# A change to a kernel

A Trainium2 kernel in raw Bass. Each change is traced through the code before it is run; then its result is given, and at the end why.

## The inputs

From the reference program:

~~~python
kernel_name = 'mk_xattn_ffn_d1_seqx_r4_89e812'
~~~

The reference program's inputs, by name, type and shape:

~~~text
x: float32 [4, 512, 512]
ctx_512: float32 [4, 512, 128]
L0_xattn_Wq: float32 [128, 128]
L0_xattn_Wk: float32 [128, 128]
L0_xattn_gamma_raw: float32 []
L0_ffn_router_w: float32 [512, 32]
L0_ffn_router_bias: float32 [32]
L0_ffn_w_gate: float32 [32, 512, 256]
L0_ffn_w_up: float32 [32, 512, 256]
L0_ffn_w_down: float32 [32, 256, 512]
L0_ffn_sw_gate: float32 [512, 512]
L0_ffn_sw_up: float32 [512, 512]
L0_ffn_sw_down: float32 [512, 512]
~~~

## The kernel

This version passes the check below. Parts that the changes do not touch are left out, as marked.

~~~python
from contextlib import ExitStack
import numpy as np
import concourse.bass as bass
from concourse import mybir
F32 = mybir.dt.float32
F16 = mybir.dt.float16
ALU = mybir.AluOpType
I32 = mybir.dt.int32
ACT = mybir.ActivationFunctionType
AX = mybir.AxisListType
P = 128
HEADS = 4
# ... lines 13 to 22 left out
class Chain:
    def __init__(self, engine, sem, base=0):
        self.engine, self.sem, self.base, self.n = engine, sem, base, 0
    def done(self, instruction):
        self.n += 1
        instruction.then_inc(self.sem, 1)
    def settle(self):
        self.engine.wait_ge(self.sem, self.base + self.n)
    def step(self, instruction):
        self.done(instruction)
        self.settle()
def xattn_moe_kernel(nc, x, ctx_in, Wq, Wk, gamma_raw, router_w, router_bias, w_gate, w_up, w_down,
                     sw_gate, sw_up, sw_down, out):
    B, N, H = x.shape
    D = ctx_in.shape[2]
    E, _, I = w_gate.shape
    SI = sw_gate.shape[1]
    RT = N // P
    KC = H // P
    IC = I // P
    TT = B * RT
# ... lines 44 to 48 left out
    SKIP = 8
    LAST_SKIP = PLAIN + (LEAST + E - 1 - PLAIN) // SKIP * SKIP
    NT = LAST_SKIP + SKIP + 2
    XG = 4
    YS = 4
    assert PLAIN % XG == SKIP % XG + 2
# ... lines 55 to 62 left out
    assert D == P and N == 512 and H == 512 and IC == 2
    with ExitStack() as stack:
        def sb(name, shape, dt=F32):
            return stack.enter_context(nc.sbuf_tensor(name, shape, dt))
        def sem(name):
            return stack.enter_context(nc.semaphore(name))
        bank = [stack.enter_context(nc.psum_tensor(f"bank{i}", [P, 512], F32)) for i in range(8)]
        xT16 = sb("xT16", [P, 2, KC, TT * P], F16)
        route = sb("route", [P, TT, E])
        acc = sb("acc", [P, TT, H])
        before = sb("before", [P, P])
        ones = sb("ones", [P, P])
        slot_base = sb("slot_base", [P, E], I32)
        slot_basef = sb("slot_basef", [P, E])
        row_id = sb("row_id", [P, TT], I32)
        row_idf = sb("row_idf", [P, TT])
        trash = sb("trash", [P, 1], I32)
        trashf = sb("trashf", [P, 1])
        tile_no = sb("tile_no", [P, NT], I32)
        tile_nof = sb("tile_nof", [P, NT])
        j_of = sb("j_of", [P, 1], I32)
        j_off = sb("j_off", [P, 1])
        expand = sb("expand", [E, TT * E])
        chosen = sb("chosen", [P, TT, E])
# ... lines 87 to 93 stand in the diff
            "wT_ready wT_copied ctxT_ready hT_ready qk_ready qk_copied sim_ready sim_copied gamma_ready "
# ... lines 95 to 106 stand in the diff
        def gu_slot(n, part, piece):
            if isinstance(n, int):
                return gu16[:, n % WS, part, 2 * piece:2 * piece + 2, :].rearrange("p k n -> p (k n)")
            return gu16[:, bass.ds(n % WS, 1), part, 2 * piece:2 * piece + 2, :].rearrange("p a k n -> p (a k n)")
        def dn_slot(n, part):
            if isinstance(n, int):
# ... lines 113 to 115 left out
        def stage_gu(n, piece):
            if isinstance(n, int):
# ... lines 118 to 120 left out
        def stage_dn(n):
            if isinstance(n, int):
                return (stage["first_dn"][:, :, :] if n == 0 else stage["dn"][:, n % 2]).rearrange("p k h -> p (k h)")
            return stage["dn"][:, bass.ds(n % 2, 1)].rearrange("p s k h -> p (s k h)")
        def load(sp, n, parity, g, u, d):
            done = n * (16 * PIECES) - 16 * PIECES
            if not (isinstance(n, int) and n < 3):
                sp.wait_ge(S["weights_low"], done)
            if not (isinstance(n, int) and n < 2):
                sp.wait_ge(S["weights_loaded"], done)
            gu, dn = (stage["first_gu"], stage["first_dn"]) if isinstance(n, int) and n == 0 else (stage["gu"][:, parity], stage["dn"][:, parity])
            arrived = S["first_loaded"] if isinstance(n, int) and n == 0 else S["weights_loaded"]
            sp.dma_start(gu[:, :, 0, :], g.rearrange("(k p) i -> p k i", p=P)).then_inc(arrived, 16)
            sp.dma_start(gu[:, :, 1, :], u.rearrange("(k p) i -> p k i", p=P)).then_inc(arrived, 16)
            sp.dma_start(dn[:, :, :], d.rearrange("(k p) h -> p k h", p=P)).then_inc(arrived, 16)
        def convert_high(act, n):
            if isinstance(n, int) and n == 0:
# ... lines 138 to 143 left out
        def convert_low(dve, n):
            for piece in range(2):
                dve.wait_ge(S["weights_high"], PIECES * n + (piece + 1))
                nc.vector.scalar_tensor_tensor(gu_slot(n, 1, piece), stage_gu(n, piece), W_SCALE, gu_slot(n, 0, piece),
                                               ALU.mult, ALU.subtract).then_inc(S["weights_low"], 16)
            dve.wait_ge(S["weights_high"], PIECES * n + PIECES)
            nc.vector.scalar_tensor_tensor(dn_slot(n, 1), stage_dn(n), W_SCALE, dn_slot(n, 0),
                                           ALU.mult, ALU.subtract).then_inc(S["weights_low"], 16)
        phase = stack.enter_context(ExitStack())
        def sb(name, shape, dt=F32):
            return phase.enter_context(nc.sbuf_tensor(name, shape, dt))
        stage["first_gu"] = sb("first_gu", [P, KC, 2, I])
        stage["first_dn"] = sb("first_dn", [P, IC, H])
        zeros = sb("zeros", [P, H])
        w_qk = sb("w_qk", [P, 2, D])
        w_qkT = sb("w_qkT", [P, 2, D])
        gcol = sb("gcol", [P, 4])
        rw = sb("rw", [P, KC, E])
# ... lines 162 to 168 stand in the diff
        sim = sb("sim", [P, RT, N])
        adj = sb("adj", [P, RT, N])
        under = tmp = sb("under", [P, RT, N])
        xT32 = under[:, :, :].rearrange("p i (k t) -> p i k t", k=KC)
# ... lines 173 to 178 stand in the diff
        ve = sb("ve", [P, 2, RT])
        sd = sb("sd", [P, 2, RT])
# ... lines 181 to 183 left out
        coefA = sb("coefA", [P, RT])
        coefB = sb("coefB", [P, RT])
# ... lines 186 to 196 left out
        one_to_8i = sb("one_to_8i", [P, 8], I32)
# ... lines 198 to 201 left out
        missed_i = sb("missed_i", [1, 1], I32)
# ... lines 203 to 216 left out
        wsel = sb("wsel", [P, RT, E])
        wsum = sb("wsum", [P, RT])
# ... lines 219 to 226 stand in the diff
                for i, w in enumerate((Wq, Wk)):
                    sp.dma_start(w_qk[:, i, :], w).then_inc(S["small_loaded"], 16)
# ... lines 229 to 236 stand in the diff
                for b in range(B):
                    if b >= 1:
                        sp.wait_ge(S["ctxT_ready"], b)
                    sp.dma_start(ctx_sb[:, :, :], ctx_in[b].rearrange("(i p) d -> p i d", p=P)).then_inc(S["ctx_loaded"], 16)
                    if b >= 1:
                        sp.wait_ge(S["base_ready"], b * RT)
                    sp.dma_start(x_sb[:, :, :], x[b].rearrange("(i p) h -> p i h", p=P)).then_inc(S["x_loaded"], 16)
                    if b >= 1:
                        store_rows(sp, b - 1)
                load(sp, 0, 0, sw_gate[:, 0:I], sw_up[:, 0:I], sw_down[0:I, :])
                store_rows(sp, B - 1)
                sp.wait_ge(S["rows_stored"], 16 * (B + 1))
                sp.wait_ge(S["zeroed"], 16 * 3)
            @block.gpsimd
            def _(pool):
                nc.gpsimd.memset(ident[:, :], 0.0).then_inc(S["ident_zero"], 1)
                pool.wait_ge(S["ident_zero"], 1)
# ... lines 254 to 259 stand in the diff
                ch = Chain(pool, S["const_step"])
                ch.done(nc.gpsimd.memset(ones[:, :], 1.0))
                ch.done(nc.gpsimd.memset(before[:, :], 1.0))
                ch.done(nc.gpsimd.memset(expand[:, :], 1.0))
                ch.done(nc.gpsimd.iota(slot_base[:, :], [[TT * P, E]], base=1, channel_multiplier=0))
                ch.done(nc.gpsimd.iota(row_id[:, :], [[P, TT]], base=1, channel_multiplier=1))
                ch.done(nc.gpsimd.iota(trash[:, :], [[0, 1]], base=TT * P + 1, channel_multiplier=1))
                ch.done(nc.gpsimd.iota(tile_no[:, :], [[1, NT]], base=0, channel_multiplier=0))
                ch.done(nc.gpsimd.iota(j_of[:, :], [[0, 1]], base=0, channel_multiplier=1))
                ch.settle()
                ch.done(nc.gpsimd.affine_select(out=before[:, :], in_=before[:, :], compare_op=ALU.is_ge, fill=0.0, base=-1,
                                         pattern=[[1, P]], channel_multiplier=-1))
                ch.step(nc.gpsimd.affine_select(out=expand[:, :], in_=expand[:, :], compare_op=ALU.is_ge, fill=0.0, base=0,
                                         pattern=[[1, TT * E]], channel_multiplier=-TT))
                nc.gpsimd.affine_select(out=expand[:, :], in_=expand[:, :], compare_op=ALU.is_ge, fill=0.0, base=TT - 1,
                                 pattern=[[-1, TT * E]], channel_multiplier=TT).then_inc(S["pool_consts"], 1)
# ... lines 276 to 286 stand in the diff
                pe.wait_ge(S["small_loaded"], 5 * 16)
                for i in range(2):
                    nc.tensor.transpose(bank[1][:, i * D:(i + 1) * D], w_qk[:, i, :], ident[:, :]).then_inc(S["wT_ready"], 1)
                pe.wait_ge(S["wT_copied"], 1)
                def queries_keys(b):
                    pe.wait_ge(S["ctx_loaded"], b * 16 + 16)
                    for i in range(RT):
                        t = nc.tensor.transpose(bank[0][:, i * P:(i + 1) * P], ctx_sb[:, i, :], ident[:, :])
                    t.then_inc(S["ctxT_ready"], 1)
                    pe.wait_ge(S["hT_ready"], b + 1)
                    if b >= 2:
                        pe.wait_ge(S["xT32_ready"], RT * (b - 1))
                    for i in range(2):
                        nc.tensor.matmul(bank[1 + i][:, :], w_qkT[:, i, :], hT[:, :], start=True, stop=True).then_inc(S["qk_ready"], 1)
                def similarities(b):
                    pe.wait_ge(S["qk_copied"], 2 * b + 2)
                    for i in range(RT):
                        if b >= 1:
                            pe.wait_ge(S["adjT_used"], RT * (b - 1) + i + 1)
# ... lines 306 to 312 stand in the diff
                    pe.wait_ge(S["few_ready"], b + 1)
                    nc.tensor.matmul(bank[7][0:1, P:P + RT], ones_col[:, :], few[:, :], start=True, stop=True).then_inc(S["few_summed"], 1)
                    pe.wait_ge(S["sim_copied"], RT * b + RT)
                    pe.wait_ge(S["adj_ready"], RT * b + RT)
                    for i in range(RT):
                        for j in range(RT):
                            t = nc.tensor.transpose(bank[3 + i][:, j * P:(j + 1) * P], adj[:, j, i * P:(i + 1) * P], ident[:, :])
# ... lines 320 to 322 left out
                    pe.wait_ge(S["xn_ready"], b + 1)
                    for i in range(RT):
                        if i >= 2:
                            pe.wait_ge(S["xT32_ready"], RT * b + i - 1)
                        for k in range(KC):
                            t = nc.tensor.transpose(bank[1 + i % 2][:, k * P:(k + 1) * P], xn[:, i, k * P:(k + 1) * P], ident[:, :])
                        t.then_inc(S["xnT_ready"], 1)
                    if b >= 1:
                        pe.wait_ge(S["scores_ready"], b)
                    for i in range(RT):
                        pe.wait_ge(S["xT32_ready"], RT * b + i + 1)
                        for k in range(KC):
                            t = nc.tensor.matmul(bank[7][:, i * E:(i + 1) * E], xT32[:, i, k, :], rw[:, k, :],
                                                 start=(k == 0), stop=(k == KC - 1))
                    t.then_inc(S["logits_ready"], 1)
            @block.scalar
            def _(act):
                act.wait_ge(S["small_loaded"], 5 * 16)
                nc.scalar.activation(gcol[:, 1:2], gcol[:, 0:1], ACT.Sigmoid).then_inc(S["gamma_ready"], 1)
# ... lines 342 to 344 left out
                def queries_keys(b):
                    act.wait_ge(S["ctxT_ready"], b + 1)
                    nc.scalar.copy(hT[:, :], bank[0][:, :]).then_inc(S["hT_ready"], 1)
                    for i, t in enumerate((qT, kT)):
                        act.wait_ge(S["qk_ready"], 2 * b + i + 1)
                        nc.scalar.copy(t[:, :], bank[1 + i][:, :]).then_inc(S["qk_copied"], 1)
# ... lines 351 to 364 left out
                for b in range(B):
# ... lines 366 to 373 left out
                    else:
                        convert_high(act, 0)
# ... lines 376 to 381 stand in the diff
                    act.wait_ge(S["logits_ready"], b + 1)
                    nc.scalar.activation(scores[:, :, :], bank[7][:, 0:RT * E].rearrange("p (i e) -> p i e", e=E),
                                         ACT.Sigmoid).then_inc(S["scores_ready"], 1)
# ... lines 385 to 387 left out
            def _(dve):
                dve.wait_ge(S["wT_ready"], 2)
                nc.vector.tensor_copy(w_qkT[:, :, :], bank[1][:, 0:2 * D].rearrange("p (a d) -> p a d", a=2)).then_inc(S["wT_copied"], 1)
                dve.wait_ge(S["gamma_ready"], 1)
# ... lines 392 to 398 stand in the diff
                    v.tensor_scalar(ve[:, :, :], mv[:, :, :, 1], EPS, None, ALU.add).then_inc(S["var_ready"], 1)
                def inverse_std(nth):
# ... lines 401 to 403 left out
                    ch.step(v.tensor_tensor(nt[:, :], rs[:, :], rs[:, :], ALU.mult))
                    ch.step(v.tensor_tensor(nt2[:, :], nt[:, :], ve[:, 0, :], ALU.mult))
                    ch.step(v.tensor_scalar(nt[:, :], nt2[:, :], -0.5, 1.5, ALU.mult, ALU.add))
                    ch.step(v.tensor_tensor(rs[:, :], rs[:, :], nt[:, :], ALU.mult))
                def x_stats(b, tiles):
                    dve.wait_ge(S["x_loaded"], b * 16 + 16)
                    for i in tiles:
                        ch.done(v.bn_stats(x_st6[:, i, :], x_sb[:, i, :]))
# ... lines 412 to 421 left out
                def coefficients(b):
                    inverse_std(2 * b + 1)
                    ch.step(v.tensor_scalar(nt[:, :], rs[:, :], gcol[:, 2:3], None, ALU.mult))
                    ch.done(v.tensor_scalar(coefA[:, :], nt[:, :], 1.0, None, ALU.add))
                    v.scalar_tensor_tensor(coefB[:, :], nt[:, :], -1.0, mv[:, 0, :, 0], ALU.mult, ALU.mult).then_inc(S["coef_ready"], 1)
                def first_guess(b):
                    ch.done(v.tensor_scalar(slope[:, 0:DVE_TILES], sd[:, 1, 0:DVE_TILES], 1.0 / (N * DENSITY), None, ALU.mult))
                    ch.done(v.tensor_scalar(slope[:, DVE_TILES:], sd[:, 1, DVE_TILES:], -0.5 / (N * DENSITY), None, ALU.mult))
                    v.scalar_tensor_tensor(mid[:, :], sd[:, 1, :], QUANTILE, mv[:, 1, :, 0], ALU.mult, ALU.add).then_inc(S["mid_ready"], 1)
                    dve.wait_ge(S["mid_ready"], b * (STEPS + 1) + 1)
                def batch(b):
                    own, acts = slice(0, DVE_TILES), slice(DVE_TILES, RT)
                    for k in range(STEPS):
# ... lines 435 to 441 left out
                        v.scalar_tensor_tensor(mid[:, :], dlt[:, :], DAMPING[k], mid[:, :], ALU.mult, ALU.add).then_inc(S["mid_ready"], 1)
# ... lines 443 to 455 left out
                    v.tensor_reduce(few[:, :], at_rank[:, :, :], AX.X, ALU.add).then_inc(S["few_ready"], 1)
                    ch.step(v.tensor_tensor(top8[:, :, :], top8[:, :, :], at_rank[:, :, :], ALU.mult))
                    ch.step(v.tensor_reduce(lo[:, :], top8[:, :, :], AX.X, ALU.add))
                    dve.wait_ge(S["few_summed"], b + 1)
                    ch.step(v.tensor_reduce(missed[:, :], bank[7][0:1, P:P + RT], AX.X, ALU.add))
                    ch.step(v.tensor_scalar(missed_i[:, :], missed[:, :], -1.0, float(N), ALU.mult, ALU.add))
                    if b + 1 < B:
                        x_stats(b + 1, range(0, RT // 2))
                    with dve.If(dve.value_load(missed_i[0:1, 0:1], min_val=0, max_val=N) > 0):
# ... lines 465 to 467 left out
                        own.step(v.tensor_tensor(rng[:, :], mx[:, :], lo[:, :], ALU.subtract))
                        own.step(v.tensor_scalar(rng[:, :], rng[:, :], 0.5, None, ALU.mult))
                        per = RT + 4
                        with dve.Fori(0, BISECTIONS) as it:
                            inner = Chain(dve, S[f"fallback{b}"], it * per + own.n)
                            inner.step(v.tensor_tensor(mid[:, :], lo[:, :], rng[:, :], ALU.add))
                            for i in range(RT):
                                inner.done(v.tensor_scalar(junk[:, i, :], sim[:, i, :], mid[:, i:i + 1], 0.0, ALU.is_ge, ALU.add,
                                                           accum_out=cnt[:, i:i + 1]))
                            inner.settle()
                            inner.step(v.scalar_tensor_tensor(dlt[:, :], cnt[:, :], KEEP - 0.5, rng[:, :], ALU.is_ge, ALU.mult))
                            inner.done(v.tensor_tensor(lo[:, :], lo[:, :], dlt[:, :], ALU.add))
                            inner.step(v.tensor_scalar(rng[:, :], rng[:, :], 0.5, None, ALU.mult))
                            assert inner.n == per
                    dve.wait_ge(S["sig_ready"], b + 1)
                    for i in range(RT):
                        v.scalar_tensor_tensor(adj[:, i, :], sim[:, i, :], lo[:, i:i + 1], adj[:, i, :],
                                               ALU.is_ge, ALU.mult).then_inc(S["adj_ready"], 1)
# ... lines 486 to 489 left out
                    for i in range(RT):
                        dve.wait_ge(S["adjT_ready"], RT * b + i + 1)
# ... lines 492 to 498 stand in the diff
                    ch.settle()
                    for i in range(RT):
                        ch.done(v.bn_aggr(mv[:, 0, i, :], st6[:, i, :]))
                    ch.settle()
# ... lines 503 to 509 stand in the diff
                        if i < RT - 1:
                            ch.done(t)
                    t.then_inc(S["xn_ready"], 1)
                    dve.wait_ge(S["xn_ready"], b + 1)
                    if b + 1 < B:
                        x_variances(b + 1)
                    def low_part(i):
                        dve.wait_ge(S["xhi_ready"], RT * b + i + 1)
                        v.tensor_tensor(xT16[:, 1, :, columns(b, i)], xT32[:, i, :, :], xT16[:, 0, :, columns(b, i)],
                                        ALU.subtract).then_inc(S["xlo_ready"], 1)
                    for i in range(RT):
                        dve.wait_ge(S["xnT_ready"], RT * b + i + 1)
                        v.tensor_copy(xT32[:, i, :, :], bank[1 + i % 2][:, :].rearrange("p (k t) -> p k t", k=KC)).then_inc(S["xT32_ready"], 1)
# ... lines 523 to 530 left out
                    dve.wait_ge(S["scores_ready"], b + 1)
                    ch.step(v.tensor_tensor(sg[:, :, :], scores[:, :, :], bias[:, :].unsqueeze(1).to_broadcast([P, RT, E]), ALU.add))
# ... lines 533 to 541 left out
                    ch.step(v.tensor_tensor(gs[:, :, 0:GROUPS], t1[:, :, :], t2[:, :, :], ALU.add))
# ... lines 543 to 550 left out
                    for i in range(RT):
                        ch.done(v.tensor_tensor(masked[:, i, :].rearrange("p (g c) -> p g c", c=EG), sg[:, i, :].rearrange("p (g c) -> p g c", c=EG),
                                                gkeep[:, i, :].unsqueeze(2).to_broadcast([P, GROUPS, EG]), ALU.mult))
# ... lines 554 to 561 left out
                    ch.step(v.scalar_tensor_tensor(wsel[:, :, :], etaken[:, :, :], LOWEST / 2, scores[:, :, :], ALU.is_le, ALU.mult))
                    ch.step(v.tensor_reduce(wsum[:, :], wsel[:, :, :], AX.X, ALU.add))
                    ch.step(v.reciprocal(wsum[:, :], wsum[:, :]))
                    for i in range(RT):
                        t = v.tensor_scalar(route[:, b * RT + i, :], wsel[:, i, :], wsum[:, i:i + 1], ROUTED_SCALE, ALU.mult, ALU.mult)
                        if i < RT - 1:
                            ch.done(t)
                    t.then_inc(S["routed"], 1)
# ... lines 570 to 575 left out
        phase.close()
        stage["gu"] = sb("stage_gu", [P, 2, KC, 2, I])
        stage["dn"] = sb("stage_dn", [P, 2, IC, H])
# ... lines 579 to 586 stand in the diff
        key8 = sb("key8", [P, TT, TOP_EXPERTS])
        key8i = sb("key8i", [P, TT, TOP_EXPERTS], I32)
        match = sb("match", [P, RT, TOP_EXPERTS, E])
# ... lines 590 to 592 left out
        n_i = sb("n_i", [E, 1], I32)
        n_t = sb("n_t", [E, 1], I32)
# ... lines 595 to 598 left out
        onehot = sb("onehot", [P, QC, NT])
        steps = sb("steps", [E, 2, NT])
        pad = sb("pad", [P, NT])
        ids = sb("ids", [P, NT])
        ids_i = sb("ids_i", [P, NT], I32)
        wts = sb("wts", [P, NT])
        tile_info = sb("tile_info", [1, 4, NT], I32)
# ... lines 606 to 613 stand in the diff
        calls = [{OPEN[h] - 1: h + 1} for h in range(SH)]
        for more in range(1, AHEAD):
# ... lines 616 to 618 left out
        def info_of(engine, what, t):
            at = tile_info[0:1, what, t:t + 1] if isinstance(t, int) else tile_info[0:1, what, bass.ds(t, 1)]
            return engine.value_load(at, min_val=0, max_val=(E - 1, 1, 1, 16 * NT)[what])
        def three(out_ap, stationary, moving, chunks):
            parts = [(0, 0), (0, 1), (1, 0)]
            for c in range(chunks):
                for a, w in parts:
                    last = nc.tensor.matmul(out_ap, stationary(a, c), moving(w, c), start=(c == 0 and (a, w) == parts[0]),
                                            stop=(c == chunks - 1 and (a, w) == parts[-1]))
            return last
        with nc.Block() as block:
            @block.sync
            def _(sp):
                for h in range(1, SH):
                    c = slice(h * I, (h + 1) * I)
                    load(sp, h, h % 2, sw_gate[:, c], sw_up[:, c], sw_down[c, :])
                for e in range(AHEAD):
                    load(sp, SH + e, (SH + e) % 2, w_gate[e], w_up[e], w_down[e])
                with sp.Fori(0, TT) as g:
                    sp.wait_ge(S["added"], g + ((SH - 1) * TT + 1))
                    sp.dma_start(out[bass.ds(g * P, P), :], acc[:, bass.ds(g, 1), :].rearrange("p a h -> p (a h)")).then_inc(S["out_stored"], 16)
                with sp.Fori(AHEAD, E - 1, 2) as e:
                    for i in range(2):
                        load(sp, e + (i + SH), (AHEAD + SH + i) % 2,
                             *(w[i:][bass.ds(e, 1)].rearrange("a k n -> (a k) n") for w in (w_gate, w_up, w_down)))
            @block.gpsimd
            def _(pool):
# ... lines 646 to 655 left out
                pool.wait_ge(S["tables_ready"], 1)
                pool.wait_ge(S["rows_stored"], 16 * (B + 1))
# ... lines 658 to 664 stand in the diff
                    if t > YS:
                        pool.wait_ge(S[f"rows_added{(t - 1) % YS}"], info_of(pool, 3, t))
                        pool.sem_inc(S["rows_apart"], 1)
                    elif t >= 1:
                        pool.wait_ge(S[f"rows_added{(t - 1) % YS}"], 16)
                    if t >= 2:
                        pool.wait_ge(S[f"rows_added{(t - 2) % YS}"], (t - 2) // YS * 16 + 16)
                    pool.wait_ge(S["y_ready"], t + 1)
                    g_.indirect_dma_start(out, bass.IndirectOffsetOnAxis(ap=ids_i[:, t:t + 1], axis=0), y[:, t % YS, :], None,
                                          compute_op=ALU.add).then_inc(S[f"rows_added{t % YS}"], 16)
                for t in range(XG + 1):
                    gather(t)
                pool.wait_ge(S["out_stored"], 16 * TT)
                for t in range(PLAIN - 1):
                    gather(t + XG + 1)
                    scatter(t)
                for group in range(PLAIN, LEAST + E, SKIP):
                    with pool.If(info_of(pool, 2, group) > 0):
                        for t in range(group, min(group + SKIP, LEAST + E)):
                            with pool.If(info_of(pool, 2, t) > 0):
# ... lines 685 to 692 stand in the diff
                def shared(n, s, first=False):
                    act.wait_ge(S["gu_ready"], n + 1)
                    if not first:
                        act.wait_ge(S["hid_ready"], n - 1)
                    a_.activation(silu[:, s, :], bank[GU[s]][:, 0:I], ACT.Silu, scale=1.0 / W_SCALE).then_inc(S["silu_ready"], 1)
# ... lines 698 to 700 left out
                    a_.copy(hT16[:, s, 0, :], bank[HT[s]][:, 0:I]).then_inc(S["hhi_ready"], 1)
                for h in range(SH):
# ... lines 703 to 705 left out
                            convert_high(act, calls[h][n])
                    with act.Fori(OPEN[h], TT - 1, 2) as g:
# ... lines 708 to 718 stand in the diff
                        act.wait_ge(S["tile_hid"], t - 1)
                    a_.activation(silu[:, s, :], bank[GU[s]][:, 0:I], ACT.Silu, scale=1.0 / W_SCALE).then_inc(S["tile_silu"], 1)
# ... lines 721 to 723 left out
                def hidden(t, s):
                    act.wait_ge(S["tile_hidT"], t + 1)
                    if not (isinstance(t, int) and t < 2):
                        act.wait_ge(S["tile_down"], t - 1)
                    a_.copy(hT16[:, s, 0, :], bank[HT[s]][:, 0:I]).then_inc(S["tile_hhi"], 1)
                def result(t, s, slot):
                    act.wait_ge(S["tile_down"], t + 1)
                    if not (isinstance(t, int) and t < YS):
# ... lines 732 to 743 stand in the diff
                        result(t - 1, 1 - s, (i + 1) % YS)
                for t in range(YS + 2):
                    step(t, (t + 2) % YS)
                with act.Fori(YS + 2, PLAIN - 3, YS) as t:
                    for i in range(YS):
                        step(t + i, i)
                with act.Fori(PLAIN, LAST_SKIP + 1, SKIP) as t:
                    with act.If(info_of(act, 2, t) > 0):
                        for i in range(SKIP):
                            with act.If(info_of(act, 2, t + i) > 0):
                                step(t + i, i % YS)
            @block.vector
            def _(dve):
                v = nc.vector
                ch = Chain(dve, S["dispatch_step"])
                def add_shared(n, g, s):
                    dve.wait_ge(S["down_ready"], n + 1)
                    a = acc[:, g, :] if isinstance(g, int) else acc[:, bass.ds(g, 1), :].rearrange("p a h -> p (a h)")
                    v.scalar_tensor_tensor(a, bank[DN[s]][:, :], 1.0 / W_SCALE, a, ALU.mult, ALU.add).then_inc(S["added"], 1)
                def shared(n, g, s):
                    dve.wait_ge(S["silu_ready"], n + 1)
                    if not (isinstance(n, int) and n < 2):
                        dve.wait_ge(S["hidT_ready"], n - 1)
                    v.scalar_tensor_tensor(hid[:, s, :], bank[GU[s]][:, I:2 * I], 1.0 / W_SCALE, silu[:, s, :],
                                           ALU.mult, ALU.mult).then_inc(S["hid_ready"], 1)
# ... lines 769 to 771 left out
                    v.tensor_tensor(hT16[:, s, 1, :], bank[HT[s]][:, 0:I], hT16[:, s, 0, :], ALU.subtract).then_inc(S["hlo_ready"], 1)
                def find_keys():
# ... lines 774 to 777 left out
                    ch.done(v.tensor_copy(tile_nof[:, :], tile_no[:, :]))
# ... lines 779 to 795 left out
                def find_records(b):
# ... lines 797 to 803 left out
                    v.tensor_scalar(record[:, g, :, 1], record[:, g, :, 1], 1.0 / W_SCALE, None, ALU.mult).then_inc(S["records_ready"], 1)
# ... lines 805 to 817 left out
                def find_slots():
# ... lines 819 to 821 left out
                    ch.step(v.tensor_scalar(target[:, :], spread[:, :, 0], j_off[:, 0:1], 1.0, ALU.add, ALU.add))
                    ch.step(v.tensor_tensor(target[:, :], target[:, :], live[:, :], ALU.mult))
                    ch.step(v.tensor_scalar(target[:, :], target[:, :], -1.0, None, ALU.add))
                    for c in range(QC):
                        t = v.tensor_scalar(onehot[:, c, :], tile_nof[:, :], target[:, c:c + 1], None, ALU.is_equal)
# ... lines 827 to 849 left out
                ch.step(v.tensor_copy(ids[:, :], bank[6][:, 0:NT]))
                ch.done(v.tensor_copy(wts[:, :], bank[6][:, NT:2 * NT]))
                ch.step(v.tensor_scalar(pad[:, :], ids[:, :], 0.0, trashf[:, 0:1], ALU.is_le, ALU.mult))
                ch.step(v.scalar_tensor_tensor(ids[:, :], ids[:, :], -1.0, pad[:, :], ALU.add, ALU.add))
                ch.done(v.tensor_copy(ids_i[:, :], ids[:, :]))
                ch.done(v.tensor_scalar(tile_info[0:1, 0, :], bank[7][0:1, 0:NT], -1.0, None, ALU.add))
# ... lines 856 to 862 stand in the diff
                ch.step(v.tensor_copy(uses_i[:, :], uses[:, :]))
                ch.step(v.tensor_scalar(uses_i[:, :], uses_i[:, :], 2, None, ALU.arith_shift_right))
                ch.step(v.tensor_copy(uses[:, :], uses_i[:, :]))
# ... lines 866 to 875 stand in the diff
                        dve.wait_ge(S["tile_hidT"], t - 1)
                    v.scalar_tensor_tensor(hid[:, s, :], bank[GU[s]][:, I:2 * I], 1.0 / W_SCALE, silu[:, s, :],
                                           ALU.mult, ALU.mult).then_inc(S["tile_hid"], 1)
                def next_weights(t):
                    with dve.If(info_of(dve, 1, t) > 0):
                        convert_low(dve, info_of(dve, 0, t) + (SH + AHEAD))
                def hidden(t, s):
# ... lines 883 to 898 stand in the diff
                    for s in range(2):
                        step(t + s, s)
# ... lines 901 to 906 left out
            def _(pe):
# ... lines 908 to 923 left out
                def gate_up(cols, s, ws):
                    return three(bank[GU[s]][:, :], lambda a, c: xT16[:, a, c, cols], lambda w, c: gu16[:, ws, w, c, :], KC)
                def transposes(s):
                    for c in range(IC):
                        t = nc.tensor.transpose(bank[HT[s]][:, c * P:(c + 1) * P], hid[:, s, c * P:(c + 1) * P], ident[:, :])
# ... lines 929 to 932 left out
                def s_down(n, s, ws):
                    pe.wait_ge(S["hlo_ready"], n + 1)
                    three(bank[DN[s]][:, :], lambda a, c: hT16[:, s, a, c * P:(c + 1) * P], lambda w, c: dn16[:, ws, w, c, :], IC).then_inc(S["down_ready"], 1)
                def s_tile(n, cols, s, h, prev):
                    if not (isinstance(n, int) and n < 2):
                        pe.wait_ge(S["hid_ready"], n - 1)
                    gate_up(cols, s, h % WS).then_inc(S["gu_ready"], 1)
                    if not (isinstance(n, int) and n < 1):
                        if not (isinstance(n, int) and n < 3):
# ... lines 942 to 960 left out
                for a in range(2):
                    for c in range(QC):
                        nc.tensor.matmul(bank[6][:, a * NT:(a + 1) * NT], tab[:, c, :, a], onehot[:, c, :], start=(c == 0), stop=(c == QC - 1))
                nc.tensor.matmul(bank[7][0:1, 0:NT], ones[0:E, 0:1], steps[:, 0, :], start=True, stop=True)
                nc.tensor.matmul(bank[7][0:1, NT:2 * NT], ones[0:E - AHEAD, 0:1], steps[0:E - AHEAD, 1, :], start=True, stop=True)
                nc.tensor.matmul(bank[7][0:1, 2 * NT:3 * NT], ones[0:E, 0:1], steps[:, 1, :], start=True, stop=True)
                t = nc.tensor.matmul(bank[7][0:1, 3 * NT:3 * NT + 1], ones[0:E, 0:1], st[:, 1:2], start=True, stop=True)
# ... lines 968 to 988 stand in the diff
                    if not (isinstance(t, int) and t < 2):
                        pe.wait_ge(S["tile_hlo"], t - 1)
                    transposes(s).then_inc(S["tile_hidT"], 1)
                def down_of(t, s):
                    w_slot = (info_of(pe, 0, t) + SH) % WS
                    pe.wait_ge(S["tile_hlo"], t + 1)
                    if not (isinstance(t, int) and t < 2):
# ... lines 996 to 1014 stand in the diff
                    for i in range(4):
                        step(t + i, i)
# ... lines 1017 to 1024 left out
def kernel(**inputs):
# ... lines 1026 to 1031 left out
    for name in _INS:
# ... lines 1033 to 1035 left out
        args.append(nc.dram_tensor(f"in_{name}_dram", a.shape, _mybir.dt.from_np(a.dtype), kind="ExternalInput").ap())
    for i, (shape, dtype) in enumerate(_OUTS):
        dt = _mybir.dt.from_np(_np.dtype(dtype))
        args.append(nc.dram_tensor(f"out_{i}_dram", shape, dt, kind="ExternalOutput").ap())
    xattn_moe_kernel(nc, *args)
    r = _run(nc, [arrays], core_ids=[0])
    return _np.asarray(r.results[0]["out_0_dram"])[:4 * 512].reshape(4, 512, 512)
~~~

## The check

Each version is built for the chip and then run in the instruction-level simulator with its race detector on. The run must end, and the outputs must be finite and agree with the reference within bounds. A version can fail by a data race, a semaphore race, a deadlock, NaN or inf, wrong values, a read of memory that it has not written, or a refusal by the build. The simulator fills memory that was never written with NaN and refuses most reads of bytes that still belong to an earlier tile.

## Change 1, to the kernel above

~~~diff
--- before.py
+++ after.py
@@ -87,7 +87,7 @@
         ident = sb("ident", [P, P])
         gu16 = sb("gu16", [P, WS, 2, KC, 2 * I], F16)
         dn16 = sb("dn16", [P, WS, 2, IC, H], F16)
-        xrows = nc.dram_tensor("xrows", [TT * P + P, H], F32).ap()
+        xrows = nc.dram_tensor("xrows", [TT * P + P, 2 * H], F16).ap()
         table = nc.dram_tensor("table", [E * TT * P, 2], F32).ap()
         names = (
             "ident_zero consts pool_consts const_step small_loaded ctx_loaded x_loaded zeroed "
@@ -95,12 +95,12 @@
             "dve_step var_ready sqrt_ready coef_ready base_ready "
             "mid_ready act_counted few_ready few_summed fallback0 fallback1 fallback2 fallback3 "
             "sig_ready adj_ready adjT_ready adjT_used "
-            "xn_ready rows_stored xnT_ready xT32_ready xhi_ready xlo_ready logits_ready scores_ready routed "
+            "xn_ready halves_high halves_low rows_stored xnT_ready xT32_ready xhi_ready xlo_ready logits_ready scores_ready routed "
             "first_loaded weights_loaded weights_high weights_low "
             "dispatch_step cum_ready records_ready scattered table_loaded counts_ready count_copied starts_ready st_ready "
             "spread_ready onehot_ready ids_psum tables_ready "
             "gu_ready silu_ready hid_ready hidT_ready hhi_ready hlo_ready down_ready added out_stored "
-            "gathered0 gathered1 gathered2 gathered3 rowsT_ready rows_high rows_low "
+            "gathered0 gathered1 gathered2 gathered3 turned0 turned1 turned2 turned3 rows_here "
             "tile_gu tile_silu tile_hid tile_hidT tile_hhi tile_hlo tile_down y_ready "
             "rows_added0 rows_added1 rows_added2 rows_added3 rows_apart").split()
         S = {n: sem(n) for n in names}
@@ -162,7 +162,6 @@
         bias = sb("bias", [P, E])
         ctx_sb = sb("ctx_sb", [P, RT, D])
         x_sb = sb("x_sb", [P, RT, H])
-        base = sb("base", [P, RT, H])
         hT = sb("hT", [P, N])
         qT = sb("qT", [P, N])
         kT = sb("kT", [P, N])
@@ -173,6 +172,7 @@
         junk = sb("junk", [P, RT, N], mybir.dt.bfloat16)
         act_junk = sb("act_junk", [P, RT - DVE_TILES, N], mybir.dt.bfloat16)
         xn = sb("xn", [P, RT, H])
+        halves = sb("halves", [P, RT, 2, H], F16)
         st6 = sb("st6", [P, RT, 6])
         x_st6 = sb("x_st6", [P, RT, 6])
         mv = sb("mv", [P, 2, RT, 2])
@@ -219,8 +219,9 @@
         def columns(b, i):
             return slice(b * N + i * P, b * N + i * P + P)
         def store_rows(sp, b):
-            sp.wait_ge(S["xn_ready"], b + 1)
-            sp.dma_start(xrows[b * N:(b + 1) * N, :].rearrange("(i p) h -> p i h", p=P), xn[:, :, :]).then_inc(S["rows_stored"], 16)
+            sp.wait_ge(S["halves_low"], b + 1)
+            sp.dma_start(xrows[b * N:(b + 1) * N, :].rearrange("(i p) h -> p i h", p=P),
+                         halves[:, :, :, :].rearrange("p i a h -> p i (a h)")).then_inc(S["rows_stored"], 16)
         with nc.Block() as block:
             @block.sync
             def _(sp):
@@ -229,8 +230,8 @@
                 sp.dma_start(gcol[:, 0:1], gamma_raw.partition_broadcast(P)).then_inc(S["small_loaded"], 16)
                 sp.dma_start(rw[:, :, :], router_w.rearrange("(k p) e -> p k e", p=P)).then_inc(S["small_loaded"], 16)
                 sp.dma_start(bias[:, :], router_bias.partition_broadcast(P)).then_inc(S["small_loaded"], 16)
-                sp.wait_ge(S["consts"], 3)
-                sp.dma_start(xrows[TT * P:, :], zeros[:, :]).then_inc(S["rows_stored"], 16)
+                sp.wait_ge(S["consts"], 4)
+                sp.dma_start(xrows[TT * P:, :], halves[:, 0, :, :].rearrange("p a h -> p (a h)")).then_inc(S["rows_stored"], 16)
                 sp.dma_start(out[TT * P:, :], zeros[:, :]).then_inc(S["zeroed"], 16)
                 for c in range(2):
                     sp.dma_start(table.rearrange("(c p s) a -> c p (s a)", c=2, p=P)[c], zeros[:, 0:E * TT]).then_inc(S["zeroed"], 16)
@@ -254,6 +255,7 @@
                 nc.gpsimd.affine_select(out=ident[:, :], in_=ident[:, :], compare_op=ALU.not_equal, fill=1.0,
                                         base=0, pattern=[[-1, P]], channel_multiplier=1).then_inc(S["consts"], 1)
                 nc.gpsimd.memset(zeros[:, :], 0.0).then_inc(S["consts"], 1)
+                nc.gpsimd.memset(halves[:, 0, :, :], 0.0).then_inc(S["consts"], 1)
                 nc.gpsimd.memset(gs[:, :, GROUPS:], LOWEST).then_inc(S["consts"], 1)
                 nc.gpsimd.memset(ones_col[:, :], 1.0).then_inc(S["consts"], 1)
                 nc.gpsimd.iota(one_to_8i[:, :], [[1, 8]], base=1, channel_multiplier=0).then_inc(S["consts"], 1)
@@ -276,11 +278,11 @@
                 for b in range(B):
                     pool.wait_ge(S["coef_ready"], b + 1)
                     pool.wait_ge(S["x_loaded"], b * 16 + 16)
-                    if b >= 1:
-                        pool.wait_ge(S["xn_ready"], b)
-                    for i in range(RT):
-                        nc.gpsimd.tensor_scalar(base[:, i, :], x_sb[:, i, :], coefA[:, i:i + 1], coefB[:, i:i + 1],
+                    for i in range(RT):
+                        nc.gpsimd.tensor_scalar(acc[:, b * RT + i, :], x_sb[:, i, :], coefA[:, i:i + 1], coefB[:, i:i + 1],
                                                 ALU.mult, ALU.add).then_inc(S["base_ready"], 1)
+                    pool.wait_ge(S["halves_high"], b + 1)
+                    nc.gpsimd.tensor_tensor(halves[:, :, 1, :], xn[:, :, :], halves[:, :, 0, :], ALU.subtract).then_inc(S["halves_low"], 1)
             @block.tensor
             def _(pe):
                 pe.wait_ge(S["consts"], 1)
@@ -306,7 +308,7 @@
                         nc.tensor.matmul(bank[3 + i][:, :], qT[:, i * P:(i + 1) * P], kT[:, :], start=True, stop=True).then_inc(S["sim_ready"], 1)
                 queries_keys(0)
                 similarities(0)
-                pe.wait_ge(S["consts"], 5)
+                pe.wait_ge(S["consts"], 6)
                 for b in range(B):
                     if b + 1 < B:
                         queries_keys(b + 1)
@@ -376,6 +378,9 @@
                     root(2 * b + 2)
                     if b + 1 < B:
                         root(2 * b + 3)
+                    act.wait_ge(S["xn_ready"], b + 1)
+                    act.wait_ge(S["rows_stored"], 16 * b + 16)
+                    nc.scalar.copy(halves[:, :, 0, :], xn[:, :, :]).then_inc(S["halves_high"], 1)
                     for i in range(RT):
                         act.wait_ge(S["xT32_ready"], RT * b + i + 1)
                         nc.scalar.copy(xT16[:, 0, :, columns(b, i)], xT32[:, i, :, :]).then_inc(S["xhi_ready"], 1)
@@ -392,7 +397,7 @@
                 ch = Chain(dve, S["dve_step"])
                 ch.done(nc.vector.tensor_scalar(gcol[:, 2:3], gcol[:, 1:2], -1.0, 1.0, ALU.mult, ALU.add))
                 ch.step(nc.vector.tensor_scalar(gcol[:, 3:4], gcol[:, 1:2], 0.5, None, ALU.mult))
-                dve.wait_ge(S["consts"], 5)
+                dve.wait_ge(S["consts"], 6)
                 ch.step(nc.vector.tensor_copy(one_to_8[:, :], one_to_8i[:, :]))
                 v = nc.vector
                 def variances():
@@ -492,7 +497,7 @@
                         v.tensor_tensor(tmp[:, i, :], adj[:, i, :], bank[3 + i][:, :], ALU.add).then_inc(S["adjT_used"], 1)
                     dve.wait_ge(S["adjT_used"], RT * b + RT)
                     for i in range(RT):
-                        ch.done(v.scalar_tensor_tensor(acc[:, b * RT + i, :], tmp[:, i, :], gcol[:, 3:4], base[:, i, :], ALU.mult, ALU.add))
+                        ch.done(v.scalar_tensor_tensor(acc[:, b * RT + i, :], tmp[:, i, :], gcol[:, 3:4], acc[:, b * RT + i, :], ALU.mult, ALU.add))
                     ch.settle()
                     for i in range(RT):
                         ch.done(v.bn_stats(st6[:, i, :], acc[:, b * RT + i, :]))
@@ -503,7 +508,7 @@
                     variances()
                     inverse_std(2 * b + 2)
                     if b >= 1:
-                        dve.wait_ge(S["rows_stored"], 16 * b + 16)
+                        dve.wait_ge(S["halves_low"], b)
                     for i in range(RT):
                         t = v.tensor_scalar(xn[:, i, :], acc[:, b * RT + i, :], mv[:, 0, i, 0:1], rs[:, i:i + 1],
                                             ALU.subtract, ALU.mult)
@@ -579,8 +584,8 @@
         silu = sb("silu", [P, 2, I])
         hid = sb("hid", [P, 2, I])
         hT16 = sb("hT16", [P, 2, 2, I], F16)
-        xg = sb("xg", [P, XG, H])
-        xgT = sb("xgT", [P, 2, 2, KC, P], F16)
+        xg = sb("xg", [P, XG, 2 * H], F16)
+        xgT = sb("xgT", [P, XG, 2, KC, P], F16)
         y = sb("y", [P, YS, H])
         carry = sb("carry", [P, 2, TT, E])
         key = sb("key", [P, TT, E])
@@ -606,8 +611,8 @@
         in_use = sb("in_use", [1, 1])
         uses = sb("uses", [1, NT])
         uses_i = sb("uses_i", [1, NT], I32)
-        last_uses = sb("last_uses", [1, YS])
-        results = sb("results", [1, YS], I32)
+        last_uses = sb("last_uses", [1, 2 * YS])
+        results = sb("results", [1, 2 * YS], I32)
         GU, HT, DN = (0, 1), (2, 3), (4, 5)
         XB = (6, 7)
         OPEN = [6] + [2] * (SH - 1)
@@ -658,7 +663,7 @@
                 pool.wait_ge(S["zeroed"], 16 * 3)
                 def gather(t):
                     if t >= XG:
-                        pool.wait_ge(S["rowsT_ready"], t - XG + 1)
+                        pool.wait_ge(S[f"turned{t % XG}"], t // XG * 16)
                     g_.indirect_dma_start(xg[:, t % XG, :], None, xrows,
                                           bass.IndirectOffsetOnAxis(ap=ids_i[:, t:t + 1], axis=0)).then_inc(S[f"gathered{t % XG}"], 16)
                 def scatter(t):
@@ -685,8 +690,11 @@
                                 gather(t + XG)
                                 scatter(t - 1)
                 landed = [pool.value_load(results[0:1, s:s + 1], min_val=16, max_val=16 * NT) for s in range(YS)]
+                turned = [pool.value_load(results[0:1, YS + x:YS + x + 1], min_val=16, max_val=16 * NT) for x in range(XG)]
                 for s in range(YS):
                     pool.wait_ge(S[f"rows_added{s}"], landed[s])
+                for x in range(XG):
+                    pool.wait_ge(S[f"turned{x}"], turned[x])
             @block.scalar
             def _(act):
                 a_ = nc.scalar
@@ -708,11 +716,12 @@
                         for s in range(2):
                             shared(g + (s + h * TT), s)
                 act.wait_ge(S["tables_ready"], 1)
-                def split_rows(t, s):
-                    act.wait_ge(S["rowsT_ready"], t + 1)
-                    if not (isinstance(t, int) and t < 2):
-                        act.wait_ge(S["tile_gu"], t - 1)
-                    a_.copy(xgT[:, s, 0, :, :], bank[XB[s]][:, :].rearrange("p (k t) -> p k t", k=KC)).then_inc(S["rows_high"], 1)
+                def turn_rows(t, x):
+                    act.wait_ge(S[f"gathered{x}"], (t - x) * (16 // XG) + 16)
+                    if not (isinstance(t, int) and t < XG):
+                        act.wait_ge(S["tile_gu"], t - XG + 1)
+                    act.sem_inc(S["rows_here"], 1)
+                    a_.dma_start_transpose(xgT[:, x, :, :, :].rearrange("p a k t -> p (a k) t"), xg[:, x, :]).then_inc(S[f"turned{x}"], 16)
                 def gates(t, s):
                     act.wait_ge(S["tile_gu"], t + 1)
                     if not (isinstance(t, int) and t < 2):
@@ -732,12 +741,12 @@
                         act.wait_ge(S[f"rows_added{slot}"], (t - slot) * (16 // YS))
                     w = wts[:, t:t + 1] if isinstance(t, int) else wts[:, bass.ds(t, 1)]
                     a_.activation(y[:, slot, :], bank[DN[s]][:, :], ACT.Identity, scale=w).then_inc(S["y_ready"], 1)
-                split_rows(0, 0)
-                split_rows(1, 1)
+                for t in range(XG - 1):
+                    turn_rows(t, t)
                 def step(t, i):
                     s = i % 2
                     gates(t, s)
-                    split_rows(t + 2, s)
+                    turn_rows(t + XG - 1, (i + 1) % XG)
                     next_weights(t)
                     hidden(t, s)
                     if not (isinstance(t, int) and t < 1):
@@ -856,7 +865,8 @@
                 ch.step(v.tensor_copy(in_use[:, :], bank[7][0:1, 3 * NT:3 * NT + 1]))
                 ch.done(v.tensor_scalar(tile_info[0:1, 2, :], tile_nof[0:1, :], in_use[0:1, 0:1], None, ALU.is_le))
                 ch.step(v.tensor_scalar(in_use[:, :], in_use[:, :], PLAIN - 1.0, None, ALU.max))
-                ch.step(v.tensor_scalar(last_uses[:, :], tile_nof[0:1, YS - 1::-1], in_use[0:1, 0:1], None, ALU.add))
+                ch.done(v.tensor_scalar(last_uses[:, 0:YS], tile_nof[0:1, YS - 1::-1], in_use[0:1, 0:1], None, ALU.add))
+                ch.step(v.tensor_scalar(last_uses[:, YS:], tile_nof[0:1, 2 * YS - 1:YS - 1:-1], in_use[0:1, 0:1], None, ALU.add))
                 ch.step(v.tensor_copy(results[:, :], last_uses[:, :]))
                 ch.step(v.tensor_scalar(results[:, :], results[:, :], 2, 4, ALU.arith_shift_right, ALU.logical_shift_left))
                 ch.step(v.tensor_scalar(uses[:, :], tile_nof[0:1, :], YS - 1.0, None, ALU.add))
@@ -866,10 +876,6 @@
                 ch.step(v.scalar_tensor_tensor(uses[:, :], uses[:, :], -1.0, bank[7][0:1, 2 * NT:3 * NT], ALU.add, ALU.add))
                 ch.done(v.tensor_scalar(tile_info[0:1, 3, :], uses[:, :], 16.0, None, ALU.mult))
                 v.tensor_copy(tile_info[0:1, 1, :], bank[7][0:1, NT:2 * NT]).then_inc(S["tables_ready"], 1)
-                def split_rows(t, s):
-                    dve.wait_ge(S["rows_high"], t + 1)
-                    v.tensor_tensor(xgT[:, s, 1, :, :], bank[XB[s]][:, :].rearrange("p (k t) -> p k t", k=KC), xgT[:, s, 0, :, :],
-                                    ALU.subtract).then_inc(S["rows_low"], 1)
                 def gates(t, s):
                     dve.wait_ge(S["tile_silu"], t + 1)
                     if not (isinstance(t, int) and t < 2):
@@ -883,16 +889,12 @@
                     dve.wait_ge(S["tile_hhi"], t + 1)
                     v.tensor_tensor(hT16[:, s, 1, :], bank[HT[s]][:, 0:I], hT16[:, s, 0, :], ALU.subtract).then_inc(S["tile_hlo"], 1)
                 dve.wait_ge(S["tables_ready"], 1)
-                split_rows(0, 0)
-                split_rows(1, 1)
                 for t in range(2):
                     gates(t, t)
-                    split_rows(t + 2, t)
                     next_weights(t)
                     hidden(t, t)
                 def step(t, s):
                     gates(t, s)
-                    split_rows(t + 2, s)
                     next_weights(t)
                     hidden(t, s)
                 with dve.Fori(2, PLAIN - 1, 2) as t:
@@ -968,21 +970,14 @@
                 t.then_inc(S["ids_psum"], 1)
                 pe.wait_ge(S["tables_ready"], 1)
                 pe.wait_ge(S["hhi_ready"], SN)
-                def rows_T(t, s, x):
-                    pe.wait_ge(S[f"gathered{x}"], (t - x) * (16 // XG) + 16)
-                    if not (isinstance(t, int) and t < 2):
-                        pe.wait_ge(S["rows_low"], t - 1)
-                    for c in range(KC):
-                        last = nc.tensor.transpose(bank[XB[s]][:, c * P:(c + 1) * P], xg[:, x, c * P:(c + 1) * P], ident[:, :])
-                    last.then_inc(S["rowsT_ready"], 1)
-                def gate_up_of(t, s):
+                def gate_up_of(t, s, x):
                     e = info_of(pe, 0, t)
                     pe.wait_ge(S["weights_low"], e * (16 * PIECES) + (SH + 1) * (16 * PIECES))
-                    pe.wait_ge(S["rows_low"], t + 1)
+                    pe.wait_ge(S[f"turned{x}"], (t - x) * (16 // XG) + 16)
                     if not (isinstance(t, int) and t < 2):
                         pe.wait_ge(S["tile_hid"], t - 1)
                     w_slot = (e + SH) % WS
-                    three(bank[GU[s]][:, :], lambda a, c: xgT[:, s, a, c, :],
+                    three(bank[GU[s]][:, :], lambda a, c: xgT[:, x, a, c, :],
                           lambda w, c: gu16[:, bass.ds(w_slot, 1), w, c, :].rearrange("p a n -> p (a n)"), KC).then_inc(S["tile_gu"], 1)
                 def hidden_T(t, s):
                     pe.wait_ge(S["tile_hid"], t + 1)
@@ -996,19 +991,15 @@
                         pe.wait_ge(S["y_ready"], t - 1)
                     three(bank[DN[s]][:, :], lambda a, c: hT16[:, s, a, c * P:(c + 1) * P],
                           lambda w, c: dn16[:, bass.ds(w_slot, 1), w, c, :].rearrange("p a n -> p (a n)"), IC).then_inc(S["tile_down"], 1)
-                rows_T(0, 0, 0)
-                rows_T(1, 1, 1)
-                gate_up_of(0, 0)
+                gate_up_of(0, 0, 0)
                 for t in range(2):
-                    rows_T(t + 2, t, t + 2)
-                    gate_up_of(t + 1, 1 - t)
+                    gate_up_of(t + 1, 1 - t, t + 1)
                     hidden_T(t, t)
                     if t:
                         down_of(t - 1, 1 - t)
                 def step(t, i):
                     s = i % 2
-                    rows_T(t + 2, s, i)
-                    gate_up_of(t + 1, 1 - s)
+                    gate_up_of(t + 1, 1 - s, (i + 3) % XG)
                     hidden_T(t, s)
                     down_of(t - 1, 1 - s)
                 with pe.Fori(2, PLAIN - 3, 4) as t:
~~~

### Trace

1. The diff, hunk by hunk.
- `xrows` becomes `[TT * P + P, 2 * H]` F16. Semaphores `rowsT_ready rows_high rows_low` go; `halves_high halves_low turned0..3 rows_here` come.
- Phase 1: `base` goes and `halves` [P, RT, 2, H] F16 comes. `store_rows` stores `halves` after `halves_low`.
- SP waits `consts` 4 and stores `halves[:, 0]` as the zero rows. Pool gains a memset that increments `consts`; two waits go from 5 to 6.
- Pool writes the affine result into `acc`, drops its `xn_ready` wait, and computes `halves[:, :, 1]`.
- ACT copies `xn` into `halves[:, :, 0]`. DVE updates `acc` in place, and before rewriting `xn` waits `halves_low`.
- Phase 2: `xg` is F16 with 2H columns, `xgT` gets XG slots, `last_uses`/`results` double.
- Gather waits `turned`; pool ends on four more waits. ACT `turn_rows` replaces `split_rows` with a DMA transpose.
- DVE `split_rows` and PE `rows_T` go, and `gate_up_of` takes a slot `x`.

2. Constants. Pool's `consts` increments run: ident 1, zeros 2, halves 3, `gs` 4, `ones_col` 5, `one_to_8i` 6. SP's wait for 4 covers both `zeros` and `halves[:, 0]`. The raised waits of 6 cover the iota. PE's early wait for 1 still means ident. Counts close.

3. Life of `halves`. For b=0 ACT waits `rows_stored` >= 16. Could that be met by something other than the zero-row store? `store_rows(0)` needs `halves_low` 1, which needs `halves_high` 1, which comes after this very wait. Only the zero store can supply 16.
For b=1 ACT waits 32, needing both stores complete, while store 1 cannot be issued before. So the DMA's partial increments cannot fill the count. The ACT overwrite follows the store's read, and pool's write of the low half follows `halves_high`. The memset of slot 0 is ordered by consts, store and `rows_stored`. Columns outside slot 0 are written by ACT and pool before store 0 reads them.

4. Life of `xn`. DVE at b waits `halves_low` >= b. Pool's low(b-1) read `xn` and follows `halves_high` b, which is ACT's read. Both readers are therefore done. PE's transposes of `xn` are followed by `xnT_ready` waits on DVE in the same batch. DMA no longer reads `xn`. Closed.

5. Life of `acc` in phase 1. Pool writes `acc[:, b * RT + i, :]`, a distinct row block per batch, so the dropped `xn_ready` wait no longer guards any reuse. DVE reads it where it read `base`; the corresponding `base_ready` wait is not among the printed lines (486 to 489 are left out), and the diff does not alter them. The in-place `scalar_tensor_tensor` has identical in1 and out patterns and is elementwise. `x_sb` reuse is still guarded by SP's `base_ready` wait.

6. A phase-1 cycle? At batch b ACT, after both `root` calls, waits `xn_ready` b+1 and then store b-1. DVE gives `xn_ready` before `x_variances(b + 1)`. Does `root(2 * b + 3)`, which precedes the new ACT wait, need anything after it? It needs `var_ready` from `x_variances(b + 1)`, which uses `x_stats` begun in batch b and the x load b+1, gated by `base_ready` (b+1)*RT. That is pool's base(b), which follows low(b-1), which follows ACT's copy in batch b-1. All are earlier.
SP reaches store b-1 after x load b, which batch b already has. Pool blocks on `halves_high` b+1 before base(b+1), but base(b+1) is first needed in batch b+1. No cycle.

7. Engine legality of the new phase-1 work. Pool `tensor_tensor` has all operands in SBUF; the skill's rule against GpSimd touching PSUM is not met. Its cross-core warning does not bite: low(b) reads what DVE and ACT wrote, in the same partitions. ACT's copy to F16 goes to SBUF. The low half is the same subtraction as before, from the same fp16 high half.

8. Gather and transpose slots, XG=4. `gather(4)` waits `turned0` >= 16, `gather(9)` waits `turned1` >= 32: the transposes of tiles 0 and 5, the previous owners. ACT's first trips turn 0, 1, 2 into slots 0, 1, 2. `step(0, 2)` turns tile 3 in slot 3; `step(6, 0)` turns 9 in slot 1. With PLAIN % 4 = 2, `step(PLAIN, 0)` turns PLAIN+3 in slot 1, and (2+3)%4 = 1 agrees. The `gathered{x}` wait for tile 9 is (9-1)*4+16 = 48, the third gather on slot 1.

9. `xgT` reuse. Turning tile 4 waits `tile_gu` >= 1, gate_up of tile 0, whose last matmul carries the increment; TensorE matmuls complete in order. PE waits for tile t at `(t - x) * 4 + 16`: tile 5, slot 1 gives 32. The next transpose on that semaphore needs `tile_gu` from that read, so increments cannot mix. PE `step(2, 0)` uses tile 3, slot (0+3)%4 = 3. Prologue calls use slots 0, 1, 2. All agree.

10. The transpose itself. Source `xg[:, x, :]` is [128, 1024] F16 and the destination is [128, 8, 128]. With chunk c = a*4+k, element [p, a, k, t] is row t, column a*512+k*128+p, exactly the layout `rows_T` and the split produced, provided the call treats a 3-D output blockwise. The Trainium skill's DMA page asks for HWDGE issue (ACT qualifies), 2-byte dtype, partitions a multiple of 16, and an SBUF destination; all hold. Slots are 2048 bytes apart, so slots keep the 32-byte alignment of the base. Its warning on corrupting transpose streams concerns different streams; every transpose here is issued from ACT. Gathers are plain indirect DMAs.

11. Removed waits. PE's `rows_low` wait also ordered gate_up(0) behind DVE's shared reads of the GU banks. Is that lost? `pe.wait_ge(S["tables_ready"], 1)` stays and is incremented by DVE at the end of its printed table code; ACT's own reads are behind its transposes in ACT's queue and PE still waits `hhi_ready`. Banks 6 and 7 get no new writer after the tables.

12. Progress in phase 2. ACT at step t needs gather t+3. Pool issues that after scatter(t-3), which needs `y_ready` t-2, given at ACT step t-2. Gather t+5 needs the transpose of t+1, issued at step t-2. The first five gathers need only `turned0`, from ACT's prologue. No cycle.

13. Tail. With last used tile u, ACT turns tiles 0..u+3; pool gathers 0..u+4. Per slot x the count is floor((u+7-x)/4). `tile_nof[0:1, 7:3:-1]` gives 7-x, plus u, shifted right 2 and left 4: 16 times that count. For u=10, x=1: 16>>2 = 4, tiles 1, 5, 9, 13. It matches. The two writes to `last_uses` are disjoint, and `step` settles both.

14. Space. Phase 1 trades 8192 bytes for 8192. Phase 2 grows 4096 in `xgT` and 32 in the small rows; sizes such as WS are left out, so the total cannot be formed. Semaphores net plus four; the printed names stay well below 256.

15. Weighing. No fault was found. The riskiest new access is the ACT transpose overwriting `xgT[:, x]`, closed by `act.wait_ge(S["tile_gu"], t - XG + 1)`. Residual doubt lies in the 3-D transpose form and the unseen space total. A pass is forecast.

Verdict before the run: it passes the check (chance of passing: 82 in 100).

### Result

The version passed the check. It also gave the right result on a Trainium2 chip.

## Why change 1 passed

A near version failed with a data race:

~~~text
RaceCondition: Single-core race (core 0)
WRITE(xn) without proper synchronization with prior op READ(xn) which is Activation instruction #103, but this WRITE is only synchronized with Activation instructions through #102.
Prior Instruction I-646 : ACT TensorCopy wait:S[rows_stored]>=64 out=[dt.float16@halves_set:[[4096, 128], [1024, 4], [1, 512]]] in=[dt.float32@xn_set:[[2048, 128], [1, 2048]]]  update:S[halves_high]++1
[cut]
~~~

From that version to this one:

~~~diff
--- before.py
+++ after.py
@@ -379,4 +379,5 @@
                     if b + 1 < B:
                         root(2 * b + 3)
+                    act.wait_ge(S["xn_ready"], b + 1)
                     act.wait_ge(S["rows_stored"], 16 * b + 16)
                     nc.scalar.copy(halves[:, :, 0, :], xn[:, :, :]).then_inc(S["halves_high"], 1)
@@ -611,6 +612,6 @@
         uses = sb("uses", [1, NT])
         uses_i = sb("uses_i", [1, NT], I32)
-        last_uses = sb("last_uses", [1, YS])
-        results = sb("results", [1, YS], I32)
+        last_uses = sb("last_uses", [1, 2 * YS])
+        results = sb("results", [1, 2 * YS], I32)
         GU, HT, DN = (0, 1), (2, 3), (4, 5)
         XB = (6, 7)
@@ -690,6 +691,9 @@
                                 scatter(t - 1)
                 landed = [pool.value_load(results[0:1, s:s + 1], min_val=16, max_val=16 * NT) for s in range(YS)]
+                turned = [pool.value_load(results[0:1, YS + x:YS + x + 1], min_val=16, max_val=16 * NT) for x in range(XG)]
                 for s in range(YS):
                     pool.wait_ge(S[f"rows_added{s}"], landed[s])
+                for x in range(XG):
+                    pool.wait_ge(S[f"turned{x}"], turned[x])
             @block.scalar
             def _(act):
@@ -862,5 +866,6 @@
                 ch.done(v.tensor_scalar(tile_info[0:1, 2, :], tile_nof[0:1, :], in_use[0:1, 0:1], None, ALU.is_le))
                 ch.step(v.tensor_scalar(in_use[:, :], in_use[:, :], PLAIN - 1.0, None, ALU.max))
-                ch.step(v.tensor_scalar(last_uses[:, :], tile_nof[0:1, YS - 1::-1], in_use[0:1, 0:1], None, ALU.add))
+                ch.done(v.tensor_scalar(last_uses[:, 0:YS], tile_nof[0:1, YS - 1::-1], in_use[0:1, 0:1], None, ALU.add))
+                ch.step(v.tensor_scalar(last_uses[:, YS:], tile_nof[0:1, 2 * YS - 1:YS - 1:-1], in_use[0:1, 0:1], None, ALU.add))
                 ch.step(v.tensor_copy(results[:, :], last_uses[:, :]))
                 ch.step(v.tensor_scalar(results[:, :], results[:, :], 2, 4, ALU.arith_shift_right, ALU.logical_shift_left))
~~~

The easiest place to break was ACT's new read of `xn`, closed by `act.wait_ge(S["xn_ready"], b + 1)` ahead of `nc.scalar.copy(halves[:, :, 0, :], xn[:, :, :])`. The near version lacked that line. Its message names an ACT read of `xn` behind `rows_stored>=64`, which is 16 * 3 + 16, so the copy at b=3, the last batch. The write is likely DVE's `tensor_scalar(xn[:, i, :], ...)` of that same batch.

Both sides start from batch 2's low half. DVE waits `halves_low` 3. ACT's count of 64 needs store 2, which itself waits `halves_low` 3. Nothing then orders ACT's read after DVE's write, so the copy could take batch 2's rows. In earlier batches `root(2 * b + 3)` likely hid this: it should need variances that DVE issues after its own `xn_ready` wait, but its body is left out, and at b=3 it is skipped.

In the other direction `dve.wait_ge(S["halves_low"], b)` protects `xn`, because pool's low half follows `halves_high`. The rule is in the message and in the code's semaphores: a write must be ordered against another engine's read. The near version also lacked the final `turned` waits. The printed message does not speak of them, so their need alone is not run.

The trace in hindsight. The forecast was right. One clause of step 11 is the wrong way round: ACT's shared reads of the GU banks stand ahead of its transposes in ACT's queue, not behind them. The conclusion holds, since PE still waits `tables_ready` and `hhi_ready`.

Steps 3, 4 and 6 hold the deciding facts, but only in part. Step 4 shows that both readers finish before DVE rewrites `xn`. Step 6 names ACT's `xn_ready` wait, but only as a link in a possible cycle; no step says that it makes ACT read batch b after DVE wrote it, and step 15 names the `xgT` overwrite as riskiest.

Step 6 rests on the left-out `root`. Step 5 leaves the `base_ready` wait open, step 10 guesses that the 3-D transpose lands chunk by chunk and that the base is aligned, and step 14 forms no space total.

The result settles the build's space, the transpose layout and the absence of a reported race in the simulator. The separate chip run gave the right result too.

To carry over. When another engine is made a reader of a buffer reused each batch, check both its wait for this batch's write and the writer's wait for that read, and trace the last batch, where skipped work can remove an accidental ordering.
